# A change to a kernel

A Trainium2 kernel in Tile for eight cores. Each change is traced through the code before it is run; then its result is given, and at the end why.

## The reference

~~~python
import numpy as np
import jax
import jax.numpy as jnp
def _softmax(x, axis=-1):
    return jax.nn.softmax(x, axis=axis)
def _gelu(x):
    return jax.nn.gelu(x, approximate=True)
def _silu(x):
    return jax.nn.silu(x)
def _sigmoid(x):
    return jax.nn.sigmoid(x)
def _layernorm(x, axis=-1, eps=1e-05):
    m = jnp.mean(x, axis=axis, keepdims=True)
    v = jnp.var(x, axis=axis, keepdims=True)
    return (x - m) / jnp.sqrt(v + eps)
def _scatter_add(tgt, idx, src, axis=0):
    return tgt.at[idx].add(src)
def _segment_sum(src, seg, n):
    return jax.ops.segment_sum(src, seg, n)
kernel_name = 'mk_seq_postln_d1_jaxref_r8_4d3ddc'
def setup_float32(seed: int=0):
    np.random.seed(seed)
    _w = jnp.asarray
    def _L0_attn_setup():
        import jax, jax.numpy as jnp
        import numpy as np
        B, S, D_IN, D_OUT, H = (2, 256, 128, 128, 16)
        HD = D_OUT // H
        key = jax.random.key(0)
        ks = jax.random.split(key, 6)
        x = jax.random.normal(ks[0], (B, S, D_IN), jnp.float32)
        Wq = jax.random.normal(ks[1], (D_IN, D_OUT), jnp.float32) * 0.02
        Wk = jax.random.normal(ks[2], (D_IN, D_OUT), jnp.float32) * 0.02
        Wv = jax.random.normal(ks[3], (D_IN, D_OUT), jnp.float32) * 0.02
        Wo = jax.random.normal(ks[4], (D_OUT, D_OUT), jnp.float32) * 0.02
        bo = jax.random.normal(ks[5], (D_OUT,), jnp.float32) * 0.02
        return {'x': x, 'Wq': Wq, 'Wk': Wk, 'Wv': Wv, 'Wo': Wo, 'bo': bo}
    _L0_attn_in = _L0_attn_setup()
    def _L0_ffn_setup():
        import jax, jax.numpy as jnp
        import numpy as np
        B, N, D, E, MULT = (4, 256, 128, 8, 4)
        F = D * MULT
        def _top2_gate(xn, Wg):
            logits = jnp.einsum('bnd,ed->bne', xn, Wg)
            probs = jax.nn.softmax(logits, axis=-1)
            top1 = jnp.argmax(probs, axis=-1)
            t1v = jnp.take_along_axis(probs, top1[..., None], axis=-1)[..., 0]
            masked = jnp.where(jax.nn.one_hot(top1, probs.shape[-1], dtype=bool), -jnp.inf, probs)
            top2 = jnp.argmax(masked, axis=-1)
            t2v = jnp.take_along_axis(masked, top2[..., None], axis=-1)[..., 0]
            denom = t1v + t2v + 1e-09
            combine = jnp.stack([t1v / denom, t2v / denom], axis=-1)
            idx = jnp.stack([top1, top2], axis=-1)
            return (combine, idx)
        key = jax.random.key(0)
        ks = jax.random.split(key, 8)
        s_in = 1.0 / np.sqrt(D)
        s_hid = 1.0 / np.sqrt(F)
        return {'x': jax.random.normal(ks[0], (B, N, D), dtype=jnp.float32), 'gamma': jnp.ones((D,), dtype=jnp.float32), 'beta': jnp.zeros((D,), dtype=jnp.float32), 'Wg': jax.random.normal(ks[1], (E, D), dtype=jnp.float32) * s_in, 'W1': jax.random.normal(ks[2], (E, D, F), dtype=jnp.float32) * s_in, 'b1': jax.random.normal(ks[3], (E, F), dtype=jnp.float32) * 0.01, 'W2': jax.random.normal(ks[4], (E, F, D), dtype=jnp.float32) * s_hid, 'b2': jax.random.normal(ks[5], (E, D), dtype=jnp.float32) * 0.01}
    _L0_ffn_in = _L0_ffn_setup()
    _d = {'L0_attn_x': _L0_attn_in['x'], 'L0_attn_Wq': _L0_attn_in['Wq'], 'L0_attn_Wk': _L0_attn_in['Wk'], 'L0_attn_Wv': _L0_attn_in['Wv'], 'L0_attn_Wo': _L0_attn_in['Wo'], 'L0_attn_bo': _L0_attn_in['bo'], 'L0_ffn_gamma': _L0_ffn_in['gamma'], 'L0_ffn_beta': _L0_ffn_in['beta'], 'L0_ffn_Wg': _L0_ffn_in['Wg'], 'L0_ffn_W1': _L0_ffn_in['W1'], 'L0_ffn_b1': _L0_ffn_in['b1'], 'L0_ffn_W2': _L0_ffn_in['W2'], 'L0_ffn_b2': _L0_ffn_in['b2']}
    _x0 = _d['L0_attn_x']
    _d['L0_attn_x'] = jax.random.normal(jax.random.fold_in(jax.random.key(0), 1), (16, 512, 128), dtype=_x0.dtype)
    del _x0
    return _d
def reference_float32(L0_attn_x, L0_attn_Wq, L0_attn_Wk, L0_attn_Wv, L0_attn_Wo, L0_attn_bo, L0_ffn_gamma, L0_ffn_beta, L0_ffn_Wg, L0_ffn_W1, L0_ffn_b1, L0_ffn_W2, L0_ffn_b2):
    def _L0_attn_ref(x, Wq, Wk, Wv, Wo, bo):
        import jax, jax.numpy as jnp
        import numpy as np
        B, S, D_IN, D_OUT, H = (2, 256, 128, 128, 16)
        HD = D_OUT // H
        b, s, _ = x.shape
        def to_heads(t):
            return t.reshape(b, s, H, HD).transpose(0, 2, 1, 3)
        Q = to_heads(x @ Wq)
        K = to_heads(x @ Wk)
        V = to_heads(x @ Wv)
        scale = 1.0 / jnp.sqrt(jnp.asarray(HD, x.dtype))
        scores = jnp.einsum('bhqd,bhkd->bhqk', Q, K) * scale
        causal_mask = jnp.triu(jnp.ones((s, s), dtype=bool), k=1)
        scores = jnp.where(causal_mask, jnp.asarray(-1000000.0, scores.dtype), scores)
        weights = jax.nn.softmax(scores, axis=-1)
        attn = jnp.einsum('bhqk,bhkd->bhqd', weights, V)
        attn = attn.reshape(b, s, D_OUT)
        return attn @ Wo + bo
    def _L0_ffn_ref(x, gamma, beta, Wg, W1, b1, W2, b2):
        import jax, jax.numpy as jnp
        import numpy as np
        B, N, D, E, MULT = (4, 256, 128, 8, 4)
        F = D * MULT
        def _top2_gate(xn, Wg):
            logits = jnp.einsum('bnd,ed->bne', xn, Wg)
            probs = jax.nn.softmax(logits, axis=-1)
            top1 = jnp.argmax(probs, axis=-1)
            t1v = jnp.take_along_axis(probs, top1[..., None], axis=-1)[..., 0]
            masked = jnp.where(jax.nn.one_hot(top1, probs.shape[-1], dtype=bool), -jnp.inf, probs)
            top2 = jnp.argmax(masked, axis=-1)
            t2v = jnp.take_along_axis(masked, top2[..., None], axis=-1)[..., 0]
            denom = t1v + t2v + 1e-09
            combine = jnp.stack([t1v / denom, t2v / denom], axis=-1)
            idx = jnp.stack([top1, top2], axis=-1)
            return (combine, idx)
        residual = x
        mu = jnp.mean(x, axis=-1, keepdims=True)
        var = jnp.mean(jnp.square(x - mu), axis=-1, keepdims=True)
        xn = (x - mu) / jnp.sqrt(var + 1e-05) * gamma + beta
        combine, idx = _top2_gate(xn, Wg)
        n_expert = Wg.shape[0]
        onehot = jax.nn.one_hot(idx, n_expert, dtype=x.dtype)
        gates = jnp.einsum('bns,bnse->ebn', combine, onehot)
        def body(acc, params):
            w1, b1e, w2, b2e, g = params
            h = jax.nn.gelu(jnp.einsum('bnd,df->bnf', xn, w1) + b1e, approximate=True)
            y = jnp.einsum('bnf,fd->bnd', h, w2) + b2e
            return (acc + g[..., None] * y, None)
        out, _ = jax.lax.scan(body, jnp.zeros_like(x), (W1, b1, W2, b2, gates))
        return residual + out
    x = L0_attn_x
    x = _layernorm(x + _L0_attn_ref(x, L0_attn_Wq, L0_attn_Wk, L0_attn_Wv, L0_attn_Wo, L0_attn_bo), axis=-1)
    x = _layernorm(x + _L0_ffn_ref(x, L0_ffn_gamma, L0_ffn_beta, L0_ffn_Wg, L0_ffn_W1, L0_ffn_b1, L0_ffn_W2, L0_ffn_b2), axis=-1)
    return x
_drawn_inputs = setup_float32
def setup_float32(seed=0):
    import zlib
    import numpy as np
    out = dict(_drawn_inputs(seed))
    spreads = {'L0_ffn_gamma': (1.0, 0.2), 'L0_ffn_beta': (0.0, 0.1)}
    factors = {'L0_attn_Wq': 8.0,
     'L0_attn_Wk': 8.0,
     'L0_attn_Wv': 4.989,
     'L0_attn_Wo': 4.59,
     'L0_ffn_b1': 22.705,
     'L0_ffn_b2': 8.0}
    for name, (base, spread) in spreads.items():
        noise = np.random.default_rng([zlib.crc32(name.encode()), seed]).standard_normal(out[name].shape)
        drawn = base * np.exp(spread * noise) if base else spread * noise
        out[name] = jnp.asarray(drawn.astype(out[name].dtype))
    for name, factor in factors.items():
        out[name] = (out[name] * factor).astype(out[name].dtype)
    return out
def setup_inputs():
    return {k: jnp.asarray(v).astype(jnp.bfloat16) for k, v in setup_float32(0).items()}
def reference(**inputs):
    out = reference_float32(**{k: v.astype(jnp.float32) for k, v in inputs.items()})
    return jax.tree.map(lambda v: v.astype(jnp.bfloat16), out)
~~~

## The kernel

This version passes the check below. Lines that stand in the diff are not repeated here, as marked.

~~~python
import ml_dtypes
import numpy as np
import concourse.bass as bass
import concourse.tile as tile
from concourse import mybir
from concourse.libnrt import (
    PhysicalAddress,
    get_dma_mask_from_physical,
    logical_to_physical_core_id,
)
BF = mybir.dt.bfloat16
F32 = mybir.dt.float32
ALU = mybir.AluOpType
ACT = mybir.ActivationFunctionType
AX = mybir.AxisListType
ET = mybir.EngineType
_N_CORES = 8
EPS = 1e-5
NB, S, D = 2, 512, 128
H, HD = 16, 8
E, F = 8, 512
def input_shard_spec():
    return {"L0_attn_x": (("core_a", "core_b", "hbm"), None, None)}
def _const_tables():
    p = np.arange(128)
# ... lines 26 to 291 stand in the diff
~~~

## The check

Each version is built for the chip and then run in the instruction-level simulator with its race detector on. The run must end, and the outputs must be finite and agree with the reference within bounds. A version can fail by a data race, a semaphore race, a deadlock, NaN or inf, wrong values, a read of memory that it has not written, or a refusal by the build. The simulator fills memory that was never written with NaN and refuses most reads of bytes that still belong to an earlier tile. Tile gives a tile its slot at its first write; tiles of one tag take their slots in the order in which the code first writes them, while other ready work may be reordered; a deadlock over slots is found when the kernel is built. The race detector takes semaphore waits and drains, with what follows from them, as order. Queue order serves between TensorE's matmuls and transposes, except in the row-tile case below; on another engine it does not order a compute instruction's write after an earlier compute instruction's read, whatever the distance. It also counts as data races, when nothing orders them, two engines on one PSUM bank and 32-partition quadrant, reads included; two matmuls from different row tiles of one tiling mode into one bank and quadrant; and two Pool instructions in which different Q7 cores both read or both write the same 16 partitions, the cores being counted from each operand's start partition. A wait on an engine's compute instruction covers its earlier compute instructions. Most reads of SBUF or PSUM bytes last written under another tensor's name are refused, padding included.

## Change 1, to the kernel above

~~~diff
--- before.py
+++ after.py
@@ -26,266 +26,360 @@
     ident = np.eye(128, dtype=np.float32)
     maskv = (p[:, None] // 32 == np.arange(32)[None, :] // 8).astype(np.float32)
     tri = (np.arange(32)[None, :] >= p[:, None] % 32).astype(np.float32)
-    maskk = ((p[:, None] % 32) // 8 == np.arange(4)[None, :]).astype(np.float32)
-    bf = np.concatenate([ident, maskv, tri], axis=1).astype(ml_dtypes.bfloat16)
-    return bf, maskk.astype(np.float32)
+    maskk = np.repeat(((p[:, None] % 32) // 8 == np.arange(4)[None, :]), 32, axis=1).astype(np.float32)
+    return np.concatenate([ident, maskk, maskv, tri], axis=1).astype(ml_dtypes.bfloat16)
+UNITS = [[0]] + [[i, 16 - i] for i in range(1, 8)] + [[8]]
+STEPS = [(kbs, pr) for kbs in UNITS for pr in range(2)]
+SCALE = float(1.0 / np.sqrt(8.0))
 def kernel(tc: tile.TileContext, ins: dict, outs: list) -> None:
     nc = tc.nc
-    x = ins["L0_attn_x"]
-    out = outs[0]
-    cbf_np, maskk_np = _const_tables()
-    cbf_d = nc.inline_tensor(cbf_np, name="cbf")
-    maskk_d = nc.inline_tensor(maskk_np, name="maskk_c")
+    cbf_d = nc.inline_tensor(_const_tables(), name="cbf")
     from contextlib import ExitStack
     with ExitStack() as ctx:
-        const = ctx.enter_context(tc.sbuf_pool(name="const", bufs=1))
-        work = ctx.enter_context(tc.sbuf_pool(name="work", bufs=2))
-        ptp = ctx.enter_context(tc.sbuf_pool(name="ptp", bufs=4))
-        hp = ctx.enter_context(tc.sbuf_pool(name="hp", bufs=4))
-        ps_sc = ctx.enter_context(tc.psum_pool(name="ps_sc", bufs=2))
-        ps_nd = ctx.enter_context(tc.psum_pool(name="ps_nd", bufs=1))
-        ps_m = ctx.enter_context(tc.psum_pool(name="ps_m", bufs=2))
-        x_sb = [const.tile([128, 4, D], BF, name=f"x_sb{b}") for b in range(NB)]
-        cbf = const.tile([128, 192], BF, name="cbf_sb")
-        maskk = const.tile([128, 4], F32, name="maskk")
-        wq = const.tile([128, 128], BF, name="wq")
-        wk = const.tile([128, 128], BF, name="wk")
-        wv = const.tile([128, 128], BF, name="wv")
-        for b in range(NB):
-            nc.sync.dma_start(out=x_sb[b][:], in_=x[b].rearrange("(t p) d -> p t d", p=128))
-        nc.scalar.dma_start(out=cbf[:], in_=cbf_d[:])
-        nc.scalar.dma_start(out=maskk[:], in_=maskk_d[:])
-        nc.sync.dma_start(out=wk[:], in_=ins["L0_attn_Wk"][:])
-        nc.scalar.dma_start(out=wq[:], in_=ins["L0_attn_Wq"][:])
-        nc.sync.dma_start(out=wv[:], in_=ins["L0_attn_Wv"][:])
-        ident = cbf[:, 0:128]
-        maskv = cbf[:, 128:160]
-        tri = cbf[:, 160:192]
-        wo_big = const.tile([128, 16, 4, 128], BF, name="wo_big")
-        nc.gpsimd.memset(wo_big[:], 0.0)
-        wo_r = ins["L0_attn_Wo"].rearrange("(q d) n -> d q n", d=8)
-        for h in range(16):
-            g = h // 4
-            eng = nc.sync if h % 2 == 0 else nc.gpsimd
-            eng.dma_start(out=wo_big[8 * h:8 * h + 8, :, g, :], in_=wo_r)
-        bo_bc = const.tile([128, D], BF, name="bo_bc")
-        nc.gpsimd.dma_start(out=bo_bc[:], in_=ins["L0_attn_bo"][:].partition_broadcast(128))
-        gam = const.tile([128, 1], BF, name="gam")
-        bet = const.tile([128, 1], BF, name="bet")
-        nc.gpsimd.dma_start(out=gam[:], in_=ins["L0_ffn_gamma"][:].rearrange("(d o) -> d o", o=1))
-        nc.gpsimd.dma_start(out=bet[:], in_=ins["L0_ffn_beta"][:].rearrange("(d o) -> d o", o=1))
-        wg = const.tile([8, 128], BF, name="wg")
-        nc.gpsimd.dma_start(out=wg[:], in_=ins["L0_ffn_Wg"][:])
-        b1sb = const.tile([32, 128], BF, name="b1sb")
-        nc.gpsimd.dma_start(out=b1sb[:], in_=ins["L0_ffn_b1"].rearrange("e (c p) -> (e c) p", p=128))
-        b2sb = const.tile([8, 128], BF, name="b2sb")
-        nc.gpsimd.dma_start(out=b2sb[:], in_=ins["L0_ffn_b2"][:])
-        w1 = const.tile([128, E, F], BF, name="w1")
-        w2 = const.tile([128, E, 4, D], BF, name="w2")
-        for e in range(0, E, 2):
-            nc.sync.dma_start(out=w1[:, e:e + 2, :], in_=ins["L0_ffn_W1"][e:e + 2].rearrange("e d f -> d e f"))
-            nc.sync.dma_start(out=w2[:, e:e + 2], in_=ins["L0_ffn_W2"][e:e + 2].rearrange("e (c p) d -> p e c d", p=128))
-        ones = const.tile([128, 32], BF, name="ones")
-        nc.vector.tensor_copy(out=ones[:], in_=maskv)
-        xb = [const.tile([128, 4, D], F32, name=f"xb{b}") for b in range(NB)]
-        for b in range(NB):
-            nc.gpsimd.tensor_tensor(out=xb[b][:], in0=x_sb[b][:], in1=bo_bc[:].unsqueeze(1).to_broadcast([128, 4, D]), op=ALU.add)
-        nhalf = const.tile([128, 8], F32, name="nhalf")
-        nc.gpsimd.memset(nhalf[:], -0.5)
-        wgt = const.tile([128, 8], BF, name="wgt")
+        _body(tc, nc, ctx, ins, outs[0], cbf_d)
+def _body(tc, nc, ctx, ins, out, cbf_d):
+    x = ins["L0_attn_x"]
+    V, P, A, T = nc.vector, nc.gpsimd, nc.scalar, nc.tensor
+    const = ctx.enter_context(tc.sbuf_pool(name="const", bufs=1))
+    work = ctx.enter_context(tc.sbuf_pool(name="work", bufs=2))
+    ptp = ctx.enter_context(tc.sbuf_pool(name="ptp", bufs=6))
+    hp = ctx.enter_context(tc.sbuf_pool(name="hp", bufs=3))
+    drp = ctx.enter_context(tc.tile_pool(name="drp", bufs=2, space=bass.MemoryType.DRAM))
+    ps_sc = ctx.enter_context(tc.psum_pool(name="ps_sc", bufs=2))
+    ps_nd = ctx.enter_context(tc.psum_pool(name="ps_nd", bufs=1))
+    ps_m = ctx.enter_context(tc.psum_pool(name="ps_m", bufs=2))
+    ctx.enter_context(tc.manual_schedule())
+    x_sb = [const.tile([128, 4, D], BF, name=f"x_sb{b}") for b in range(NB)]
+    cbf = const.tile([128, 320], BF, name="cbf_sb")
+    wq = const.tile([128, 128], BF, name="wq")
+    wk = const.tile([128, 128], BF, name="wk")
+    wv = const.tile([128, 128], BF, name="wv")
+    wo = const.tile([128, 128], BF, name="wo")
+    nc.sync.dma_start(out=x_sb[0][:], in_=x[0].rearrange("(p t) d -> p t d", t=4))
+    A.dma_start(out=cbf[:], in_=cbf_d[:])
+    nc.sync.dma_start(out=wk[:], in_=ins["L0_attn_Wk"][:])
+    A.dma_start(out=wq[:], in_=ins["L0_attn_Wq"][:])
+    nc.sync.dma_start(out=wv[:], in_=ins["L0_attn_Wv"][:])
+    nc.sync.dma_start(out=x_sb[1][:], in_=x[1].rearrange("(p t) d -> p t d", t=4))
+    nc.sync.dma_start(out=wo[:], in_=ins["L0_attn_Wo"][:])
+    ident = cbf[:, 0:128]
+    maskk = cbf[:, 128:256].rearrange("p (j c) -> p j c", j=4)
+    maskv = cbf[:, 256:288]
+    tri = cbf[:, 288:320]
+    warm = const.tile([128, 1], F32, name="warm")
+    V.memset(warm[:], 0.0)
+    A.activation(warm[:], warm[:], ACT.Exp)
+    nhalf = const.tile([128, 8], F32, name="nhalf")
+    P.memset(nhalf[:], -0.5)
+    econst = const.tile([128, 32], F32, name="econst")
+    P.memset(econst[:], float(np.e))
+    bo_bc = const.tile([128, D], BF, name="bo_bc")
+    P.dma_start(out=bo_bc[:], in_=ins["L0_attn_bo"][:].partition_broadcast(128))
+    gam = const.tile([128, 1], BF, name="gam")
+    bet = const.tile([128, 1], BF, name="bet")
+    P.dma_start(out=gam[:], in_=ins["L0_ffn_gamma"][:].rearrange("(d o) -> d o", o=1))
+    P.dma_start(out=bet[:], in_=ins["L0_ffn_beta"][:].rearrange("(d o) -> d o", o=1))
+    wg = const.tile([8, 128], BF, name="wg")
+    P.dma_start(out=wg[:], in_=ins["L0_ffn_Wg"][:])
+    b1sb = const.tile([32, 128], BF, name="b1sb")
+    P.dma_start(out=b1sb[:], in_=ins["L0_ffn_b1"].rearrange("e (c p) -> (e c) p", p=128))
+    b2sb = const.tile([8, 128], BF, name="b2sb")
+    P.dma_start(out=b2sb[:], in_=ins["L0_ffn_b2"][:])
+    w1 = const.tile([128, E, F], BF, name="w1")
+    w2 = const.tile([128, E, 4, D], BF, name="w2")
+    for e in range(0, E, 2):
+        nc.sync.dma_start(out=w1[:, e:e + 2, :], in_=ins["L0_ffn_W1"][e:e + 2].rearrange("e d f -> d e f"))
+        nc.sync.dma_start(out=w2[:, e:e + 2], in_=ins["L0_ffn_W2"][e:e + 2].rearrange("e (c p) d -> p e c d", p=128))
+    xb = [const.tile([128, 4, D], F32, name=f"xb{b}") for b in range(NB)]
+    qt = [const.tile([128, S], BF, name=f"qt{b}") for b in range(NB)]
+    xt = [const.tile([128, S], BF, name=f"xt{b}") for b in range(NB)]
+    kbd = [const.tile([128, 16, 4, 32], BF, name=f"kbd{b}") for b in range(NB)]
+    vbd = [const.tile([128, 16, 4, 32], BF, name=f"vbd{b}") for b in range(NB)]
+    wgt = const.tile([128, 8], BF, name="wgt")
+    b1t = const.tile([128, 32], F32, name="b1t")
+    gt = [const.tile([128, 4, 8], F32, name=f"gt{b}") for b in range(NB)]
+    x2 = [const.tile([128, 4, D], F32, name=f"x2{b}") for b in range(NB)]
+    xnt = [const.tile([128, S], BF, name=f"xnt{b}") for b in range(NB)]
+    acc = [const.tile([128, 4, D], F32, name=f"acc{b}") for b in range(NB)]
+    attnT = [const.tile([128, 16, 32], BF, name=f"attnT{b}") for b in range(NB)]
+    mine = [const.tile([128, 4, D], BF, name=f"mine{b}") for b in range(NB)]
+    recv = [const.tile([128, _N_CORES, 4, D], BF, name=f"recv{b}") for b in range(NB)]
+    def prep_small():
         t = ps_m.tile([128, 512], BF, name="misc")
-        nc.tensor.transpose(t[:, 0:8], wg[:], ident[0:8, 0:8])
-        nc.tensor.transpose(t[:, 8:40], b1sb[:], ident[0:32, 0:32])
-        nc.vector.tensor_copy(out=wgt[:], in_=t[:, 0:8])
-        b1t = const.tile([128, 32], F32, name="b1t")
-        nc.vector.tensor_copy(out=b1t[:], in_=t[:, 8:40])
-        qt, kbd, vbd = [], [], []
-        for b in range(NB):
-            xt = work.tile([128, S], BF, name="xt")
-            t = ps_m.tile([128, 512], BF, name="misc")
-            for i in range(4):
-                nc.tensor.transpose(t[:, i * 128:(i + 1) * 128], x_sb[b][:, i, :], ident)
-            nc.vector.tensor_copy(out=xt[:], in_=t[:])
-            q = const.tile([128, S], BF, name=f"qt{b}")
-            t = ps_m.tile([128, 512], F32, name="misc")
-            nc.tensor.matmul(t[:], wq[:], xt[:], start=True, stop=True)
-            nc.vector.tensor_copy(out=q[:], in_=t[:])
-            kt = work.tile([128, S], BF, name="kt")
-            t = ps_m.tile([128, 512], F32, name="misc")
-            nc.tensor.matmul(t[:], wk[:], xt[:], start=True, stop=True)
-            nc.vector.tensor_copy(out=kt[:], in_=t[:])
-            kb_t = const.tile([128, 16, 4, 32], BF, name=f"kbd{b}")
+        T.transpose(t[:, 0:8], wg[:], ident[0:8, 0:8])
+        T.transpose(t[:, 8:40], b1sb[:], ident[0:32, 0:32])
+        V.tensor_copy(out=wgt[:], in_=t[:, 0:8])
+        V.tensor_copy(out=b1t[:], in_=t[:, 8:40])
+    def prep_xt(b):
+        t = ps_m.tile([128, 4, 128], BF, name="misc")
+        for i in range(4):
+            T.transpose(t[:, i], x_sb[b][:, i, :], ident)
+        V.tensor_copy(out=xt[b][:].rearrange("d (p t) -> d t p", t=4), in_=t[:])
+    kt = [const.tile([128, 16, 32], BF, name=f"kt{b}") for b in range(NB)]
+    def evac(eng, o, i):
+        if eng is A:
+            A.copy(out=o, in_=i)
+        else:
+            eng.tensor_copy(out=o, in_=i)
+    def prep_k(b, eng):
+        t = ps_m.tile([128, 512], F32, name="misc")
+        T.matmul(t[:], wk[:], xt[b][:], start=True, stop=True)
+        evac(eng, kt[b][:].rearrange("p k c -> p (k c)"), t[:])
+    def prep_kbd(b, k4, eng):
+        eng.tensor_tensor(out=kbd[b][:, k4 * 4:k4 * 4 + 4], in0=kt[b][:, k4 * 4:k4 * 4 + 4].unsqueeze(2).to_broadcast([128, 4, 4, 32]),
+                          in1=maskk.unsqueeze(1).to_broadcast([128, 4, 4, 32]), op=ALU.mult)
+    def prep_q(b, eng):
+        t = ps_m.tile([128, 512], F32, name="misc")
+        T.matmul(t[:], wq[:], xt[b][:], start=True, stop=True)
+        evac(eng, qt[b][:], t[:])
+    def prep_v(b, k4):
+        t = ps_m.tile([128, 512], F32, name="misc")
+        for i in range(4):
+            kb = k4 * 4 + i
             for j in range(4):
-                nc.vector.tensor_scalar(kb_t[:, :, j, :], kt[:].rearrange("p (k c) -> p k c", c=32), maskk[:, j:j + 1], None, op0=ALU.mult)
-            v = const.tile([128, 16, 4, 32], BF, name=f"vbd{b}")
-            xt4 = work.tile([128, 16, 4, 32], BF, name="xt4")
-            for j in range(4):
-                nc.vector.tensor_copy(out=xt4[:, :, j, :], in_=xt[:].rearrange("p (k c) -> p k c", c=32))
-            for k4 in range(4):
-                t = ps_m.tile([128, 512], F32, name="misc")
-                for i in range(4):
-                    kb = k4 * 4 + i
-                    lhs = xt4[:, kb].rearrange("p j c -> p (j c)")
-                    nc.tensor.matmul(t[:, i * 128:(i + 1) * 128], lhs, wv[:], start=True, stop=True)
-                nc.vector.tensor_tensor(
-                    out=v[:, k4 * 4:k4 * 4 + 4].rearrange("p k g c -> p (k g) c"),
-                    in0=t[:].rearrange("p (a c) -> p a c", c=32),
-                    in1=maskv.unsqueeze(1).to_broadcast([128, 16, 32]), op=ALU.mult)
-            qt.append(q)
-            kbd.append(kb_t)
-            vbd.append(v)
-        units = [[0]] + [[i, 16 - i] for i in range(1, 8)] + [[8]]
-        scale = float(1.0 / np.sqrt(8.0))
-        last_exp = None
-        abds = []
-        for b in range(NB):
-            num = ps_nd.tile([128, S], F32, name="num")
-            den = ps_nd.tile([128, S], F32, name="den")
-            for u, kbs in enumerate(units):
-                w_tot = sum(512 - 32 * kb for kb in kbs)
-                for pr in range(2):
-                    sc = ps_sc.tile([128, 2, 512], F32, name="sc")
-                    pt = ptp.tile([128, 2, 512], BF, name="pt")
-                    c0 = 0
-                    for kb in kbs:
-                        w = 512 - 32 * kb
-                        for gi in range(2):
-                            g = pr * 2 + gi
-                            nc.tensor.matmul(sc[:, gi, c0:c0 + w],
-                                             kbd[b][32 * g:32 * g + 32, kb].rearrange("p j c -> p (j c)"),
-                                             qt[b][32 * g:32 * g + 32, 32 * kb:512],
-                                             start=True, stop=True)
-                        c0 += w
-                    last_exp = nc.scalar.activation(pt[:, :, 0:w_tot], sc[:, :, 0:w_tot], ACT.Exp, scale=scale)
-                    c0 = 0
-                    for kb in kbs:
-                        w = 512 - 32 * kb
-                        nc.vector.tensor_tensor(out=pt[:, :, c0:c0 + 32], in0=pt[:, :, c0:c0 + 32],
-                                                in1=tri.unsqueeze(1).to_broadcast([128, 2, 32]), op=ALU.mult)
-                        for gi in range(2):
-                            g = pr * 2 + gi
-                            first = kb == 0
-                            last = kb == 8
-                            nc.tensor.matmul(num[32 * g:32 * g + 32, 32 * kb:512], vbd[b][:, kb, g, :],
-                                             pt[:, gi, c0:c0 + w], start=first, stop=last, skip_group_check=True)
-                            nc.tensor.matmul(den[32 * g:32 * g + 32, 32 * kb:512], ones[:],
-                                             pt[:, gi, c0:c0 + w], start=first, stop=last, skip_group_check=True)
-                        c0 += w
-            rec = work.tile([128, S], F32, name="rec")
-            nc.vector.reciprocal(rec[:], den[:])
-            at = work.tile([128, S], BF, name="at")
-            nc.vector.tensor_tensor(out=at[:].rearrange("p (i q) -> p q i", i=16), in0=num[:].rearrange("p (q i) -> p q i", i=16),
-                                    in1=rec[:].rearrange("p (q i) -> p q i", i=16), op=ALU.mult)
-            abd = const.tile([128, 16, 4, 32], BF, name=f"abd{b}")
-            for j in range(4):
-                nc.vector.tensor_scalar(abd[:, :, j], at[:].rearrange("p (i q) -> p i q", i=16), maskk[:, j:j + 1], None, op0=ALU.mult)
-            abds.append(abd)
-        recv = const.tile([128, _N_CORES, NB, 4, D], BF, name="recv")
-        mine = const.tile([128, NB, 4, D], BF, name="mine")
-        for b in range(NB):
-            pj = ps_m.tile([128, 4, D], F32, name="misc")
-            for qi in range(16):
-                lhs = abds[b][:, qi].rearrange("p j q -> p (j q)")
-                nc.tensor.matmul(pj[:].rearrange("p t d -> p (t d)"), lhs,
-                                 wo_big[:, qi].rearrange("p g n -> p (g n)"), start=qi == 0, stop=qi == 15)
-            z = work.tile([128, 4, D], F32, name="z")
-            nc.vector.tensor_tensor(out=z[:], in0=pj[:], in1=xb[b][:], op=ALU.add)
-            st = work.tile([128, 4, 6], F32, name="st")
-            mv = work.tile([128, 4, 2], F32, name="mv")
-            for i in range(4):
-                nc.vector.bn_stats(st[:, i], z[:, i])
-                nc.vector.bn_aggr(mv[:, i], st[:, i])
-            vv = work.tile([128, 2, 4], F32, name="vv")
-            nc.vector.tensor_scalar(vv[:, 0], mv[:, :, 1], EPS, None, op0=ALU.add)
-            nc.vector.tensor_scalar(vv[:, 1], mv[:, :, 1], 1.0 + EPS, EPS * EPS, op0=ALU.mult, op1=ALU.add)
-            rr = work.tile([128, 2, 4], F32, name="rr")
-            nc.gpsimd.tensor_tensor(out=rr[:], in0=vv[:], in1=nhalf[:].rearrange("p (a c) -> p a c", a=2), op=ALU.pow)
-            r1x2 = work.tile([128, 4], F32, name="r1x2")
-            nc.vector.tensor_scalar(r1x2[:], rr[:, 0], 2.0, None, op0=ALU.mult)
-            xh = work.tile([128, 4, D], BF, name="xh")
-            x2 = work.tile([128, 4, D], F32, name="x2")
-            for i in range(4):
-                nc.vector.tensor_scalar(xh[:, i], z[:, i], mv[:, i, 0:1], rr[:, 1, i:i + 1], op0=ALU.subtract, op1=ALU.mult)
-                nc.vector.tensor_scalar(x2[:, i], z[:, i], mv[:, i, 0:1], r1x2[:, i:i + 1], op0=ALU.subtract, op1=ALU.mult)
-            t = ps_m.tile([128, 512], BF, name="misc")
-            for i in range(4):
-                nc.tensor.transpose(t[:, i * 128:(i + 1) * 128], xh[:, i, :], ident)
-            xnt = work.tile([128, S], BF, name="xnt")
-            nc.vector.tensor_scalar(xnt[:], t[:], gam[:], bet[:], op0=ALU.mult, op1=ALU.add)
-            lg = ps_m.tile([128, 4, 8], F32, name="misc")
-            for i in range(4):
-                nc.tensor.matmul(lg[:, i], xnt[:, i * 128:(i + 1) * 128], wgt[:], start=True, stop=True)
-            lgs = work.tile([128, 4, 8], F32, name="lgs")
-            nc.vector.tensor_copy(out=lgs[:], in_=lg[:])
-            m8 = work.tile([128, 4, 8], F32, name="m8")
-            for i in range(4):
-                nc.vector.max(m8[:, i], lgs[:, i])
-            ex = work.tile([128, 4, 8], F32, name="ex")
-            nc.vector.tensor_tensor(out=ex[:], in0=lgs[:], in1=m8[:, :, 0:1].to_broadcast([128, 4, 8]), op=ALU.subtract)
-            nc.scalar.activation(ex[:], ex[:], ACT.Exp)
-            zs = work.tile([128, 4], F32, name="zs")
-            nc.vector.tensor_reduce(zs[:], ex[:], axis=AX.X, op=ALU.add)
-            msk = work.tile([128, 4, 8], F32, name="msk")
-            nc.vector.tensor_tensor(out=msk[:], in0=lgs[:], in1=m8[:, :, 1:2].to_broadcast([128, 4, 8]), op=ALU.is_ge)
-            nc.vector.tensor_tensor(out=ex[:], in0=ex[:], in1=msk[:], op=ALU.mult)
-            ts = work.tile([128, 4], F32, name="ts")
-            nc.vector.tensor_reduce(ts[:], ex[:], axis=AX.X, op=ALU.add)
-            nc.vector.scalar_tensor_tensor(ts[:], zs[:], 1e-9, ts[:], op0=ALU.mult, op1=ALU.add)
-            nc.vector.reciprocal(ts[:], ts[:])
-            gt = work.tile([128, 4, 8], F32, name="gt")
-            nc.vector.tensor_tensor(out=gt[:], in0=ex[:], in1=ts[:].unsqueeze(2).to_broadcast([128, 4, 8]), op=ALU.mult)
-            gtb = work.tile([128, 4, 8], BF, name="gtb")
-            nc.vector.tensor_copy(out=gtb[:], in_=gt[:])
-            t = ps_m.tile([128, 512], BF, name="misc")
-            for i in range(4):
-                nc.tensor.transpose(t[0:8, i * 128:(i + 1) * 128], gtb[:, i, :], ident)
-            gtt = work.tile([8, S], BF, name="gtt")
-            nc.vector.tensor_copy(out=gtt[:], in_=t[0:8, :])
-            t = ps_m.tile([128, 4, D], F32, name="misc")
-            for i in range(4):
-                nc.tensor.matmul(t[:, i], gtt[:, i * 128:(i + 1) * 128], b2sb[:], start=True, stop=True)
-            acc = work.tile([128, 4, D], F32, name="acc")
-            nc.vector.tensor_tensor(out=acc[:], in0=t[:], in1=x2[:], op=ALU.add)
-            for e in range(E):
-                ht = hp.tile([128, 4, S], BF, name="ht")
-                for c in range(4):
-                    hps = ps_sc.tile([128, 2, 512], F32, name="sc")
-                    nc.tensor.matmul(hps[:, 0], w1[:, e, c * 128:(c + 1) * 128], xnt[:], start=True, stop=True)
-                    nc.scalar.activation(ht[:, c], hps[:, 0], ACT.Gelu_apprx_tanh, bias=b1t[:, e * 4 + c:e * 4 + c + 1])
-                y = ps_m.tile([128, 4, D], F32, name="misc")
-                for i in range(4):
-                    for c in range(4):
-                        nc.tensor.matmul(y[:, i], ht[:, c, i * 128:(i + 1) * 128], w2[:, e, c], start=c == 0, stop=c == 3)
-                for i in range(4):
-                    nc.vector.scalar_tensor_tensor(acc[:, i], y[:, i], gt[:, i, e:e + 1], acc[:, i], op0=ALU.mult, op1=ALU.add)
-            for i in range(4):
-                nc.vector.bn_stats(st[:, i], acc[:, i])
-                nc.vector.bn_aggr(mv[:, i], st[:, i])
-            v3 = work.tile([128, 4], F32, name="v3")
-            nc.vector.tensor_scalar(v3[:], mv[:, :, 1], EPS, None, op0=ALU.add)
-            r3 = work.tile([128, 4], F32, name="r3")
-            nc.gpsimd.tensor_tensor(out=r3[:], in0=v3[:], in1=nhalf[:, 0:4], op=ALU.pow)
-            for i in range(4):
-                nc.vector.tensor_scalar(mine[:, b, i], acc[:, i], mv[:, i, 0:1], r3[:, i:i + 1], op0=ALU.subtract, op1=ALU.mult)
-        with tc.collective(replica_groups=[list(range(8))], shared_outs=[recv[:]], sems=1) as cc:
-            recv_sem = cc.sems[0]
-            for arm in tc.SwitchCoreId(engines=[ET.Pool, ET.SP], n=128):
-                rank = arm.logical % 8
-                root = logical_to_physical_core_id(arm.logical - rank, arm.node_id_4)
-                ra = PhysicalAddress.from_phys(root, node_id=arm.node_id_4)
-                if rank != 0:
-                    mask = get_dma_mask_from_physical(arm.pa.phys, root)
-                    cc.remote_dma(recv[:, rank], mine[:], remote_sem=recv_sem, pid=ra.pnc,
-                                  routing_id=ra.rid, dma_engine_mask=mask)
-                else:
-                    cc.wait_entry_barrier(synchronizes=[recv[:]])
-                    total = 0
-                    for r in range(1, 8):
-                        src = logical_to_physical_core_id(arm.logical + r, arm.node_id_4)
-                        total += bin(get_dma_mask_from_physical(src, root)).count("1")
-                    cc.wait_inc(recv_sem, total, acquire=[recv[:]])
-                    o = out.rearrange("(r b) (t p) d -> r b p t d", b=NB, p=128)
-                    for r in range(8):
-                        for b in range(NB):
-                            src = mine[:, b] if r == 0 else recv[:, r, b]
-                            nc.sync.dma_start(out=o[r, b], in_=src)
+                T.matmul(t[32 * j:32 * j + 32, i * 128:(i + 1) * 128], xt[b][:, kb * 32:kb * 32 + 32], wv[:],
+                         start=True, stop=True, skip_group_check=True)
+        V.tensor_tensor(out=vbd[b][:, k4 * 4:k4 * 4 + 4].rearrange("p k g c -> p (k g) c"),
+                        in0=t[:].rearrange("p (a c) -> p a c", c=32),
+                        in1=maskv.unsqueeze(1).to_broadcast([128, 16, 32]), op=ALU.mult)
+    sct, ptt, ndt = {}, {}, {}
+    def wid(kbs):
+        return sum(512 - 32 * kb for kb in kbs)
+    def att_s(b, n):
+        kbs, pr = STEPS[n]
+        sc = ps_sc.tile([128, 2, 512], F32, name="sc")
+        c0 = 0
+        for kb in kbs:
+            w = 512 - 32 * kb
+            for gi in range(2):
+                g = pr * 2 + gi
+                T.matmul(sc[:, gi, c0:c0 + w], kbd[b][32 * g:32 * g + 32, kb].rearrange("p j c -> p (j c)"),
+                         qt[b][32 * g:32 * g + 32, 32 * kb:512], start=True, stop=True)
+            c0 += w
+        pt = ptp.tile([128, 2, 512], BF, name="pt")
+        A.activation(pt[:, :, 0:c0], sc[:, :, 0:c0], ACT.Exp, scale=SCALE)
+        c0 = 0
+        for kb in kbs:
+            V.tensor_tensor(out=pt[:, :, c0:c0 + 32], in0=pt[:, :, c0:c0 + 32],
+                            in1=tri.unsqueeze(1).to_broadcast([128, 2, 32]), op=ALU.mult)
+            c0 += 512 - 32 * kb
+        ptt[b, n] = pt
+    def att_pv(b, n):
+        kbs, pr = STEPS[n]
+        pt = ptt.pop((b, n))
+        if n == 0:
+            for i in range(2):
+                ndt[i] = ps_nd.tile([128, S], F32, name=f"nd{i}")
+        nd = ndt[pr]
+        c0 = 0
+        for kb in kbs:
+            w = 512 - 32 * kb
+            first, last = kb == 0, kb == 8
+            for dn in range(2):
+                for gi in range(2):
+                    o = ((dn ^ pr) * 64) + 32 * gi
+                    lhs = maskv if dn else vbd[b][:, kb, pr * 2 + gi, :]
+                    T.matmul(nd[o:o + 32, 32 * kb:512], lhs, pt[:, gi, c0:c0 + w],
+                             start=first, stop=last, skip_group_check=True)
+            c0 += w
+    rect, att_t, scr = {}, {}, {}
+    def att_norm(b, pr):
+        if pr == 0:
+            rect[b] = work.tile([128, S], F32, name="rec")
+            att_t[b] = work.tile([128, 16, 32], BF, name="at")
+            scr[b] = drp.tile([128, S], BF, name="scr")
+        nd = ndt[pr]
+        lo, ot = pr * 64, 64 - pr * 64
+        V.reciprocal(rect[b][lo:lo + 64], nd[ot:ot + 64, :])
+        V.tensor_tensor(out=att_t[b][lo:lo + 64].rearrange("p i q -> p q i"), in0=nd[lo:lo + 64].rearrange("p (q i) -> p q i", i=16),
+                        in1=rect[b][lo:lo + 64].rearrange("p (q i) -> p q i", i=16), op=ALU.mult)
+        nc.sync.dma_start(out=scr[b][lo:lo + 64, :], in_=att_t[b][lo:lo + 64].rearrange("p i q -> p (i q)"))
+    def att_shuffle(b):
+        src = scr[b][:].rearrange("(h d) (q c) -> d q h c", d=8, c=32)
+        for i in range(8):
+            nc.sync.dma_start(out=attnT[b][i::8], in_=src[i])
+    mvt = {}
+    def ffn_pre1(b):
+        pj = ps_m.tile([128, 4, D], F32, name="misc")
+        av = attnT[b][:].rearrange("p h c -> p (h c)")
+        for t in range(4):
+            T.matmul(pj[:, t], av[:, t::4], wo[:], start=True, stop=True)
+        z = work.tile([128, 4, D], F32, name="z")
+        V.tensor_tensor(out=z[:], in0=pj[:], in1=xb[b][:], op=ALU.add)
+        st = work.tile([128, 4, 6], F32, name="st")
+        mv = work.tile([128, 4, 2], F32, name="mv")
+        for i in range(4):
+            V.bn_stats(st[:, i], z[:, i])
+        for i in range(4):
+            V.bn_aggr(mv[:, i], st[:, i])
+        vv = work.tile([128, 2, 4], F32, name="vv")
+        V.tensor_scalar(vv[:, 0], mv[:, :, 1], EPS, None, op0=ALU.add)
+        V.tensor_scalar(vv[:, 1], mv[:, :, 1], 1.0 + EPS, EPS * EPS, op0=ALU.mult, op1=ALU.add)
+        rr = work.tile([128, 2, 4], F32, name="rr")
+        P.tensor_tensor(out=rr[:], in0=vv[:], in1=nhalf[:].rearrange("p (a c) -> p a c", a=2), op=ALU.pow)
+        mvt[b] = (z, mv, rr)
+    def ffn_pre2(b):
+        z, mv, rr = mvt[b]
+        xh = work.tile([128, 4, D], BF, name="xh")
+        r1x2 = work.tile([128, 4], F32, name="r1x2")
+        for i in range(4):
+            V.tensor_scalar(xh[:, i], z[:, i], mv[:, i, 0:1], rr[:, 1, i:i + 1], op0=ALU.subtract, op1=ALU.mult)
+        P.tensor_scalar(r1x2[:], rr[:, 0], 2.0, None, op0=ALU.mult)
+        for i in range(4):
+            P.tensor_scalar(x2[b][:, i], z[:, i], mv[:, i, 0:1], r1x2[:, i:i + 1], op0=ALU.subtract, op1=ALU.mult)
+        t = ps_m.tile([128, 512], BF, name="misc")
+        for i in range(4):
+            T.transpose(t[:, i * 128:(i + 1) * 128], xh[:, i, :], ident)
+        V.tensor_scalar(xnt[b][:], t[:], gam[:], bet[:], op0=ALU.mult, op1=ALU.add)
+        lg = ps_m.tile([128, 4, 8], F32, name="misc")
+        for i in range(4):
+            T.matmul(lg[:, i], xnt[b][:, i * 128:(i + 1) * 128], wgt[:], start=True, stop=True)
+        lgs = work.tile([128, 4, 8], F32, name="lgs")
+        V.tensor_copy(out=lgs[:], in_=lg[:])
+        m8 = work.tile([128, 4, 8], F32, name="m8")
+        for i in range(4):
+            V.max(m8[:, i], lgs[:, i])
+        ex = work.tile([128, 4, 8], F32, name="ex")
+        V.tensor_tensor(out=ex[:], in0=lgs[:], in1=m8[:, :, 0:1].to_broadcast([128, 4, 8]), op=ALU.subtract)
+        P.tensor_tensor(out=ex[:], in0=econst[:].rearrange("p (a c) -> p a c", a=4), in1=ex[:], op=ALU.pow)
+        msk = work.tile([128, 4, 8], F32, name="msk")
+        V.tensor_tensor(out=msk[:], in0=lgs[:], in1=m8[:, :, 1:2].to_broadcast([128, 4, 8]), op=ALU.is_ge)
+        mvt[b] = (ex, msk)
+    def ffn_pre3(b):
+        ex, msk = mvt[b]
+        zs = work.tile([128, 4], F32, name="zs")
+        V.tensor_reduce(zs[:], ex[:], axis=AX.X, op=ALU.add)
+        V.tensor_tensor(out=ex[:], in0=ex[:], in1=msk[:], op=ALU.mult)
+        ts = work.tile([128, 4], F32, name="ts")
+        V.tensor_reduce(ts[:], ex[:], axis=AX.X, op=ALU.add)
+        V.scalar_tensor_tensor(ts[:], zs[:], 1e-9, ts[:], op0=ALU.mult, op1=ALU.add)
+        V.reciprocal(ts[:], ts[:])
+        V.tensor_tensor(out=gt[b][:], in0=ex[:], in1=ts[:].unsqueeze(2).to_broadcast([128, 4, 8]), op=ALU.mult)
+        gtb = work.tile([128, 4, 8], BF, name="gtb")
+        V.tensor_copy(out=gtb[:], in_=gt[b][:])
+        t = ps_m.tile([128, 512], BF, name="misc")
+        for i in range(4):
+            T.transpose(t[0:8, i * 128:(i + 1) * 128], gtb[:, i, :], ident)
+        gtt = work.tile([8, S], BF, name="gtt")
+        V.tensor_copy(out=gtt[:], in_=t[0:8, :])
+        t = ps_m.tile([128, 4, D], F32, name="misc")
+        for i in range(4):
+            T.matmul(t[:, i], gtt[:, i * 128:(i + 1) * 128], b2sb[:], start=True, stop=True)
+        V.tensor_tensor(out=acc[b][:], in0=t[:], in1=x2[b][:], op=ALU.add)
+    htt = {}
+    def moe_up(b, e):
+        ht = hp.tile([128, 4, S], BF, name="ht")
+        for c2 in range(2):
+            hps = ps_sc.tile([128, 2, 512], F32, name="sc")
+            for k in range(2):
+                c = c2 * 2 + k
+                T.matmul(hps[:, k], w1[:, e, c * 128:(c + 1) * 128], xnt[b][:], start=True, stop=True)
+                A.activation(ht[:, c], hps[:, k], ACT.Gelu_apprx_tanh, bias=b1t[:, e * 4 + c:e * 4 + c + 1])
+        htt[b, e] = ht
+    def moe_down(b, e):
+        ht = htt.pop((b, e))
+        y = ps_nd.tile([128, 4, D], F32, name=f"nd{e % 2}")
+        for i in range(4):
+            for c in range(4):
+                T.matmul(y[:, i], ht[:, c, i * 128:(i + 1) * 128], w2[:, e, c], start=c == 0, stop=c == 3)
+        for i in range(4):
+            V.scalar_tensor_tensor(acc[b][:, i], y[:, i], gt[b][:, i, e:e + 1], acc[b][:, i], op0=ALU.mult, op1=ALU.add)
+    def final_ln(b):
+        st = work.tile([128, 4, 6], F32, name="st")
+        mv = work.tile([128, 4, 2], F32, name="mv")
+        for i in range(4):
+            V.bn_stats(st[:, i], acc[b][:, i])
+        for i in range(4):
+            V.bn_aggr(mv[:, i], st[:, i])
+        v3 = work.tile([128, 4], F32, name="v3")
+        V.tensor_scalar(v3[:], mv[:, :, 1], EPS, None, op0=ALU.add)
+        r3 = work.tile([128, 4], F32, name="r3")
+        P.tensor_tensor(out=r3[:], in0=v3[:], in1=nhalf[:, 0:4], op=ALU.pow)
+        for i in range(4):
+            V.tensor_scalar(mine[b][:, i], acc[b][:, i], mv[:, i, 0:1], r3[:, i:i + 1], op0=ALU.subtract, op1=ALU.mult)
+    def send(cc, b):
+        recv_sem = cc.sems[b]
+        for arm in tc.SwitchCoreId(engines=[ET.Pool, ET.SP], n=128):
+            rank = arm.logical % 8
+            root = logical_to_physical_core_id(arm.logical - rank, arm.node_id_4)
+            ra = PhysicalAddress.from_phys(root, node_id=arm.node_id_4)
+            if rank != 0:
+                mask = get_dma_mask_from_physical(arm.pa.phys, root)
+                cc.remote_dma(recv[b][:, rank], mine[b][:], remote_sem=recv_sem, pid=ra.pnc,
+                              routing_id=ra.rid, dma_engine_mask=mask)
+            else:
+                if b == 0:
+                    cc.wait_entry_barrier(synchronizes=[recv[0][:], recv[1][:]])
+                o = out.rearrange("(r b) (p t) d -> b p r (t d)", b=NB, t=4)[b]
+                nc.sync.dma_start(out=o[:, 0], in_=mine[b][:].rearrange("p t d -> p (t d)"))
+                total = 0
+                for r in range(1, 8):
+                    src = logical_to_physical_core_id(arm.logical + r, arm.node_id_4)
+                    total += bin(get_dma_mask_from_physical(src, root)).count("1")
+                cc.wait_inc(recv_sem, total, acquire=[recv[b][:]])
+                nc.sync.dma_start(out=o[:, 1:8], in_=recv[b][:, 1:8].rearrange("p r t d -> p r (t d)"))
+    prep_xt(0)
+    prep_k(0, A)
+    prep_q(0, V)
+    prep_kbd(0, 0, V)
+    fill = {}
+    def add(b, n, f):
+        fill.setdefault((b, n), []).append(f)
+    order = [0, 3, 1, 2]
+    for i, k4 in enumerate(order):
+        if i > 0:
+            add(0, i - 1, lambda k4=k4: prep_kbd(0, k4, P))
+        add(0, i, lambda k4=k4: prep_v(0, k4))
+    add(0, 5, prep_small)
+    add(0, 6, lambda: prep_xt(1))
+    add(0, 7, lambda: prep_k(1, V))
+    for i, k4 in enumerate(order):
+        add(0, 8 + i, lambda k4=k4: prep_kbd(1, k4, P))
+    add(0, 12, lambda: prep_q(1, V))
+    for i, k4 in enumerate(order):
+        add(0, 13 + i, lambda k4=k4: prep_v(1, k4))
+    add(1, 0, lambda: att_norm(0, 0))
+    add(1, 0, lambda: att_norm(0, 1))
+    add(1, 0, lambda: att_shuffle(0))
+    add(1, 10, lambda: ffn_pre1(0))
+    add(1, 12, lambda: ffn_pre2(0))
+    add(1, 15, lambda: ffn_pre3(0))
+    for b in range(NB):
+        P.tensor_tensor(out=xb[b][:], in0=x_sb[b][:], in1=bo_bc[:].unsqueeze(1).to_broadcast([128, 4, D]), op=ALU.add)
+    seq = [(b, n) for b in range(NB) for n in range(18)]
+    pv = []
+    for idx, (b, n) in enumerate(seq):
+        att_s(b, n)
+        pv.append((b, n))
+        while pv and (pv[0][0] < b or len(pv) > (4 if b == 1 and n < 5 else 2)):
+            att_pv(*pv.pop(0))
+        for f in fill.get((b, n), []):
+            f()
+    while pv:
+        att_pv(*pv.pop(0))
+    moe_up(0, 0)
+    att_norm(1, 0)
+    att_norm(1, 1)
+    att_shuffle(1)
+    mseq = [(b, e) for b in range(NB) for e in range(E)]
+    def moe(i):
+        b, e = mseq[i]
+        if i + 1 < len(mseq):
+            moe_up(*mseq[i + 1])
+        moe_down(b, e)
+        if (b, e) == (0, 4):
+            ffn_pre1(1)
+        if (b, e) == (0, 5):
+            ffn_pre2(1)
+        if (b, e) == (0, 6):
+            ffn_pre3(1)
+        if (b, e) == (1, 1):
+            final_ln(0)
+    for i in range(14):
+        moe(i)
+    with tc.collective(replica_groups=[list(range(8))], shared_outs=[recv[0][:], recv[1][:]], sems=2) as cc:
+        send(cc, 0)
+        moe(14)
+        moe(15)
+        final_ln(1)
+        send(cc, 1)
~~~

### Trace

1. Hunks in order.
 - Constants: `maskk` becomes a bf16 [128,128] block inside `cbf`, which widens to 320 columns. `UNITS` and `STEPS` give 9 units × 2 = 18 steps.
 - Pools: `ptp` 6, `hp` 3, a DRAM pool `drp`, PSUM tags `sc` (2 slots × 2 banks), `nd0`, `nd1`, `misc` (2 slots), and `manual_schedule`.
 - Loads: token = 4p+t; `wo` replaces `wo_big`.
 - Prep: `prep_xt`, `prep_k`, `prep_kbd` (partly on Pool), `prep_v` by column tiles.
 - Attention: `nd0`/`nd1` each hold numerator and denominator halves, and a DRAM shuffle fills `attnT`.
 - FFN: split stages, Pool `pow` in place of Exp, `y` in `nd{e % 2}`.
 - Send: `recv`, `mine` and the semaphore are split per batch, with two sends inside one collective.
 - Driver: `fill` and `pv` set the order.

2. Constants and space. 128+128+32+32 = 320, and the slices 0:128, 128:256, 256:288, 288:320 match. `maskk[p, 32j+c]` is 1 when (p%32)//8 == j. PSUM: `sc` 4 banks, `nd0` and `nd1` 2, `misc` 2, which is exactly 8. The large SBUF items are `w1` 8 KiB, `w2` 8, two `recv` 16, `kbd`/`vbd` 16, `ht` 12 and `pt` 12, far below 208 KiB.

3. Token layout. `x_sb[b][:, i, :]` holds tokens 4p+i. `xt[b][:].rearrange("d (p t) -> d t p", t=4)` puts column p of transpose i at 4p+i, so `xt` is in token order. `xb` and `out` use the same 4p+t. Consistent.

4. `prep_v`: does it still give 128 rows of (j, c)? Each matmul has K=128, M=32, output `t[32 * j:32 * j + 32, ...]`, so keys kb*32+c repeat at four row blocks. The four column tiles write different quadrants of one bank. `start=True` for a later i clears bits and leaves data, and nothing accumulates. The mask leaves head j in columns n//8 == j. All use the full row tile, so no row-tile clash arises.

5. Order of prep against use. kbd 0 precedes the loop; kbd 3, 1, 2 come after steps 0, 1, 2. Step 2 uses kb 1 and 15 (blocks 0 and 3), and step 8 uses 4 and 12. The PV of step 0 is issued at step 2, and v0 is made at step 0. The PV of step 2 needs v0 and v3, made at steps 0 and 1. For b=1: xt at 6, k at 7, kbd 8 to 11, q at 12, v 13 to 16, all before (1,0). Every read has an earlier writer.

6. Scores. For pr=0, row tiles 0 and 32 go to banks gi=0 and gi=1; for pr=1, 64 and 96. The kb pair stays in its bank with the same row tile. Widths: step 0 has 512, i=1 gives 480+32 = 512, i=7 gives 288+224 = 512, the last 256. Exp reads `0:c0` only. Nothing unwritten is read.

7. `att_pv`. pr=0: numerator rows 0 and 32, denominator 64 and 96. pr=1: numerator 64 and 96, denominator 0 and 32. The eight (dn, gi) streams own separate quadrants, four per tile. The Trainium skill's PSUM page states that `first_mm` clears a bank only on the quadrants written; so can the denominator's start destroy the numerator's sum? It cannot, as their quadrants differ. kb=0 starts each over columns 0:512 and kb=8 comes last. `maskv` as weights sums c for j == m//8, which is the old `ones` table.

8. `att_norm`. `lo`=0, `ot`=64 for pr=0: the reciprocal reads denominators 64:128 into `rect` 0:64, and the multiply has one PSUM input at 0 and one SBUF input at 0. pr=1 mirrors this. There are no two SBUF inputs in different quadrants.

9. Shuffle. The reference reshapes without transposing heads: row = 32h + tok//16, column = 8(tok%16)+d. `at[p,i,q]` holds token 16q+i at p=8h+d. `scr` viewed `(h d) (q c) -> d q h c` gives src[d][i][h][c], landing on partition 8i+d, position (h, c). So `attnT` is indexed by column and by row 32h+c, as required. `attnT[b][i::8]` steps partitions by 8: is that legal? The skill's DMA rule forbids later dims from stepping partitions; here the step is in dim 0. The one-row step rule is for compute engines and this is a DMA. Eight DMAs fill 128 partitions. `scr` is a pool tile, so its two writes precede the reads by dependency tracking. `av[:, t::4]` selects rows 4p+t, 128 columns, matching `xb`.

10. Slots, in fixed order. At (1,0) the outstanding `pt` tiles are (0,16), (0,17), (1,0); the PVs of b=0 are drained, then `att_norm(0, ...)` is emitted. At (1,4) five are live and (1,0) pops, first writing the new `nd0`; the old `nd0` readers are already in the code. At (1,5) five are live of six, then three pop. `ht`: two live of three. `moe_down(0,0)` takes `nd0` after `att_norm(1,0)`. `misc` tiles are each evacuated within their function. `z`, `mv` and `st` with two slots: the third `mv` is in `final_ln(0)` at (1,1), long after `ffn_pre2(0)`. No slot wait points at later code.

11. FFN. Pool operands are all SBUF: `vv`, `nhalf`, `z`, `mv`, `rr`, `r1x2`, `x2`, `ex`, `econst`, and `v3`, `r3` in `final_ln`. All start at partition 0, so each Q7 core keeps its own 16 partitions. e^(logit−max) with base e and non-positive exponents is finite and equals the Exp it replaces. `ffn_pre3` writes `gt` and `acc` before `moe_down`: b=0 at (1,15), b=1 after `moe_down(0, 6)`, while the first use is `moe_down(1, 0)`. `moe_up(1,0)` is issued by `moe(7)` and needs `xnt[1]`, made after (0,5). `prep_small` at (0,5) precedes the uses of `wgt` and `b1t`.

12. PSUM sharing. `moe_up` writes bank k of `hps` and ACT reads bank k; the next matmul goes to the other bank. `y` groups run one after another in i, each completing its four c before the next start clears bits. Tile serializes same-bank accesses by two engines, so the VectorE reads wait for the bank's writers.

13. Sends. `cc.sems[b]` keeps batches on separate semaphores, so a count for batch 1 cannot meet batch 0's wait. `total` sums the mask bits of seven senders, one DMA each per semaphore. The root calls `wait_entry_barrier` once, naming both receive tiles, before either wait. `mine[0]` is final at (1,1), before the collective. Can the root's first wait hang? Senders' first DMA needs only `mine[0]` and the entry handshake, so nothing later at the root feeds it. Slot 0 of `recv` is never written, and the store reads `1:8`; `mine` supplies rank 0. The output view `b p r (t d)` maps batch 2r+b, token 4p+t. How the collective treats compute between two switches is not in the printed lines.

14. Weighing. The riskiest new accesses are the DRAM shuffle through `attnT[b][i::8]` and the second send without its own barrier. The first closes on dim 0 carrying the partition step and the index match of step 9; the second on `shared_outs=[recv[0][:], recv[1][:]]` and separate semaphores. No fault was found, so a pass is forecast, with builder behaviour around the split collective as the residual doubt.

Verdict before the run: it passes the check (chance of passing: 82 in 100).

### Result

The version passed the check.

## Why change 1 passed

A near version gave wrong values:

~~~text
AssertionError: relative error 4.189601e-01 > 2e-2
assert 0.4189601188036172 < 0.02
~~~

From that version to this one (the hunks that bear on the fault; 2 others are left out):

~~~diff
--- before.py
+++ after.py
@@ -70,6 +70,4 @@
     V.memset(warm[:], 0.0)
     A.activation(warm[:], warm[:], ACT.Exp)
-    ones = const.tile([128, 32], BF, name="ones")
-    V.memset(ones[:], 1.0)
     nhalf = const.tile([128, 8], F32, name="nhalf")
     P.memset(nhalf[:], -0.5)
@@ -178,5 +179,5 @@
                 for gi in range(2):
                     o = ((dn ^ pr) * 64) + 32 * gi
-                    lhs = ones[:] if dn else vbd[b][:, kb, pr * 2 + gi, :]
+                    lhs = maskv if dn else vbd[b][:, kb, pr * 2 + gi, :]
                     T.matmul(nd[o:o + 32, 32 * kb:512], lhs, pt[:, gi, c0:c0 + w],
                              start=first, stop=last, skip_group_check=True)
@@ -328,17 +329,17 @@
     for i, k4 in enumerate(order):
         if i > 0:
-            add(0, i - 1, lambda k4=k4: prep_kbd(0, k4))
+            add(0, i - 1, lambda k4=k4: prep_kbd(0, k4, P))
         add(0, i, lambda k4=k4: prep_v(0, k4))
     add(0, 5, prep_small)
     add(0, 6, lambda: prep_xt(1))
-    add(0, 7, lambda: prep_k(1))
+    add(0, 7, lambda: prep_k(1, V))
     for i, k4 in enumerate(order):
-        add(0, 8 + i, lambda k4=k4: prep_kbd(1, k4))
+        add(0, 8 + i, lambda k4=k4: prep_kbd(1, k4, P))
     add(0, 12, lambda: prep_q(1, V))
     for i, k4 in enumerate(order):
         add(0, 13 + i, lambda k4=k4: prep_v(1, k4))
-    add(1, 1, lambda: att_norm(0, 0))
-    add(1, 1, lambda: att_norm(0, 1))
-    add(1, 1, lambda: att_shuffle(0))
+    add(1, 0, lambda: att_norm(0, 0))
+    add(1, 0, lambda: att_norm(0, 1))
+    add(1, 0, lambda: att_shuffle(0))
     add(1, 10, lambda: ffn_pre1(0))
     add(1, 12, lambda: ffn_pre2(0))
@@ -351,9 +352,8 @@
         att_s(b, n)
         pv.append((b, n))
+        while pv and (pv[0][0] < b or len(pv) > (4 if b == 1 and n < 5 else 2)):
+            att_pv(*pv.pop(0))
         for f in fill.get((b, n), []):
             f()
-        lag = 2 if not (b == 1 and n < 5) else 4
-        while len(pv) > lag:
-            att_pv(*pv.pop(0))
     while pv:
         att_pv(*pv.pop(0))
~~~

Attention could most easily break in two places.

First, the denominator. Rows of `pt` stack four heads (j, c), so a table of all ones would sum four heads into each row. `lhs = maskv if dn else vbd[...]` keeps only rows with j == m//8, as the earlier kernel's `ones`, a copy of `maskv`, did.

Second, the last P·V products. After (0,17), the pairs (0,16) and (0,17), which carry kb=8, are still pending. The `while` with `pv[0][0] < b` issues them at (1,0), before the fills run `att_norm(0, ...)`. Tile's dependencies follow the order in which the code is written, so a norm written earlier reads unfinished sums.

The near version had both faults. `V.memset(ones[:], 1.0)` summed all four heads. Its fills ran before the pops: at (1,1) `pv` held four entries with `lag` 4, so `att_norm(0, ...)` came before both kb=8 products, and queries 256 to 511 of batch 0 lost those of keys 256 to 287 that the causal mask lets them see.

Its message, relative error 4.189601e-01, is finite wrong values and fits both. Likely the `ones` table dominates, since it touches every head, query and batch; neither fault was run alone (not run). The rule comes from the code and reference: softmax divides by one head's full sum.

The trace in hindsight. The forecast was right. Steps 7 and 10 decided it: step 7 found that `maskv` sums c only for j == m//8, and step 10 that "the PVs of b=0 are drained, then `att_norm(0, ...)` is emitted". Those are the two points at which the near version goes wrong. Step 14 nevertheless named the shuffle and the second send as riskiest. The doubt left in step 13, compute between two switches of one collective, is settled for this check by the pass; it rested on lines not printed. The simulator pass settles nothing about the chip.

To carry over. When heads are stacked along the contraction rows, check that the denominator's weights select one head; when products lag behind scores, count the pending ones at the point where the normalisation is written.
